# A change to a kernel

A Trainium2 kernel in Tile for eight cores. Each change is traced through the code before it is run; then its result is given, and at the end why.

## The inputs

From the reference program:

~~~python
kernel_name = 'mk_adaln_d1_jaxref_r4_6be65d'
~~~

The reference program's inputs, by name, type and shape, before any split over the cores:

~~~text
L0_attn_x: bfloat16 [2, 2048, 256]
L0_attn_Wq: bfloat16 [256, 256]
L0_attn_Wk: bfloat16 [256, 256]
L0_attn_Wv: bfloat16 [256, 256]
L0_attn_Wo: bfloat16 [256, 256]
L0_ffn_w1s: bfloat16 [256, 1024]
L0_ffn_w2s: bfloat16 [256, 1024]
L0_ffn_w3s: bfloat16 [1024, 256]
L0_ffn_W1: bfloat16 [8, 256, 1024]
L0_ffn_W2: bfloat16 [8, 256, 1024]
L0_ffn_W3: bfloat16 [8, 1024, 256]
L0_ffn_Wg: bfloat16 [256, 8]
L0_c: bfloat16 [2, 256]
L0_wmod: bfloat16 [256, 1536]
~~~

## The kernel

This version passes the check below.

~~~python
import numpy as np
import concourse.bass as bass
from concourse import mybir
from concourse.kernels.custom_comms.mesh import tile_mesh_allgather_device
F32 = mybir.dt.float32
F32R = mybir.dt.float32r
BF = mybir.dt.bfloat16
I32 = mybir.dt.int32
AF = mybir.ActivationFunctionType
OP = mybir.AluOpType
AX = mybir.AxisListType
PSUM = bass.MemoryType.PSUM
C = 112
NE = 8
WB = 6
SHIFT = 35.0
def input_shard_spec():
    return {"L0_c": ("core_a", None)}
def kernel(tc, ins, outs):
    nc = tc.nc
    V, A, G, T, SY = nc.vector, nc.scalar, nc.gpsimd, nc.tensor, nc.sync
    mm = T.matmul
    x_d = ins["L0_attn_x"][:, :, :].rearrange("b s d -> (b s) d")
    out_d = outs[0][:, :, :].rearrange("b s d -> (b s) d")
    pid = nc.partition_id()
    with (
        tc.tile_pool(name="const", bufs=1) as cp,
        tc.tile_pool(name="wts", bufs=1) as wp,
        tc.tile_pool(name="work", bufs=1) as kp,
        tc.tile_pool(name="ps", bufs=1, space=PSUM) as pp,
        tc.tile_pool(name="tmp", bufs=2) as at,
    ):
        def bank(i, shape, dtype=F32):
            return pp.tile(shape, dtype, name=f"b{i}", tag=f"b{i}", bufs=1)
        rot = {"m": 0, "s": 0}
        def mbank(shape, dtype=F32):
            rot["m"] += 1
            return bank(6 + rot["m"] % 2, shape, dtype)
        def sbank(shape, dtype=F32, n=5):
            rot["s"] += 1
            return bank(rot["s"] % n, shape, dtype)
        ak_cm = tc.tile_pool(name="akeep", bufs=1)
        ak = ak_cm.__enter__()
        xt = kp.tile([128, 5, 256], BF, name="xt")
        halo = ((pid * 4 + 31) % 32) * 128
        cT = cp.tile([128, 2], BF, name="cT")
        SY.dma_start(cT[:], ins["L0_c"][:, :].rearrange("o (k p) -> p (o k)", p=128))
        SY.dma_start(xt[:, 0, :], x_d[bass.ds(halo, 128), :])
        SY.dma_start(xt[:, 1:5, :], x_d[bass.ds(pid * 512, 512), :].rearrange("(n p) d -> p n d", p=128))
        wmod = ak.tile([128, 2, 1536], BF, name="wmod")
        wmod_d = ins["L0_wmod"][:, :].rearrange("(k p) d -> p k d", p=128)
        A.dma_start(wmod[:, :, 0:512], wmod_d[:, :, 0:512])
        wnat = {}
        for n in ("Wq", "Wk", "Wv"):
            wnat[n] = ak.tile([128, 2, 256], BF, name="nat" + n)
            (A if n != "Wv" else SY).dma_start(wnat[n][:], ins["L0_attn_" + n][:, :].rearrange("(k p) d -> p k d", p=128))
        flag_t = nc.inline_tensor(np.repeat(np.array([[0.0], [1], [1], [1], [0], [1], [1], [1]], np.float32), 128, 1))
        flag = cp.tile([128, 1], F32, name="flag")
        SY.dma_start(flag[:], flag_t[bass.ds(pid, 1), :].rearrange("a p -> p a"))
        wnat["Wo"] = ak.tile([128, 2, 256], BF, name="natWo")
        SY.dma_start(wnat["Wo"][:], ins["L0_attn_Wo"][:, :].rearrange("(k p) d -> p k d", p=128))
        SY.dma_start(wmod[:, :, 512:1536], wmod_d[:, :, 512:1536])
        wg = cp.tile([128, 2, 8], BF, name="wg")
        SY.dma_start(wg[:], ins["L0_ffn_Wg"][:, :].rearrange("(k p) e -> p k e", p=128))
        w1, w2, w3 = [], [], []
        def load_ffn(e):
            w1.append(wp.tile([128, 2, 1024], BF, name="w1", tag="w1", bufs=WB))
            w2.append(wp.tile([128, 2, 1024], BF, name="w2", tag="w2", bufs=WB))
            w3.append(wp.tile([128, 8, 256], BF, name="w3", tag="w3", bufs=WB))
            if e == 0:
                a, b, c = ins["L0_ffn_w1s"][:, :], ins["L0_ffn_w2s"][:, :], ins["L0_ffn_w3s"][:, :]
            else:
                a, b, c = (ins["L0_ffn_" + n][e - 1, :, :] for n in ("W1", "W2", "W3"))
            SY.dma_start(w1[e][:], a.rearrange("(k p) n -> p k n", p=128))
            SY.dma_start(w2[e][:], b.rearrange("(k p) n -> p k n", p=128))
            SY.dma_start(w3[e][:], c.rearrange("(k p) n -> p k n", p=128))
        ones = cp.tile([128, 128], F32, name="ones")
        V.memset(ones[:], 1.0)
        warm = cp.tile([128, 1], F32, name="warm")
        A.activation(warm[:], ones[:, 0:1], AF.Exp)
        identb = cp.tile([128, 128], BF, name="identb")
        G.affine_select(identb[:], ones[:], [[1, 128]], OP.is_equal, 0.0, base=0, channel_multiplier=-1)
        identf = cp.tile([128, 128], F32, name="identf")
        V.tensor_copy(identf[:], identb[:])
        pio = cp.tile([128, 2], I32, name="pio")
        G.iota(pio[:], [[0, 2]], base=0, channel_multiplier=1)
        V.tensor_scalar(pio[:], pio[:], 4, 1, OP.logical_shift_right, OP.bitwise_and)
        eo = cp.tile([128, 2], F32, name="eo")
        V.tensor_copy(eo[:, 1:2], pio[:, 1:2])
        V.tensor_scalar(eo[:, 0:1], pio[:, 0:1], -1.0, 1.0, OP.mult, OP.add)
        maskU = cp.tile([128, 2, 128], mybir.dt.int8, name="maskU")
        G.affine_select(maskU[:], ones[:].unsqueeze(1).to_broadcast([128, 2, 128]), [[0, 2], [-1, 128]], OP.is_gt, 0.0, base=0, channel_multiplier=1)
        nhalf = cp.tile([128, 5], F32, name="nhalf")
        G.memset(nhalf[:], -0.5)
        gbc = kp.tile([128, 2, 256], F32, name="gbc")
        mod8 = kp.tile([128, 8], F32, name="mod8")
        x2 = kp.tile([128, 4, 256], F32, name="x2")
        h2n = kp.tile([128, 4, 256], BF, name="h2n")
        h2Th = kp.tile([128, 2, 512], BF, name="h2Th")
        oh = kp.tile([128, 4, 8], BF, name="oh")
        S = kp.tile([128, 4, NE * C], BF, name="S")
        outt = kp.tile([128, 4, 256], BF, name="outt")
        slot = kp.tile([128, 4], F32, name="slot")
        posv = kp.tile([128, 4], F32, name="posv")
        rc = kp.tile([128, 4, 16], F32, name="rc")
        acts = kp.tile([128, 8, 512], BF, name="acts")
        V1 = ak.tile([128, 5, 16, 32], F32, name="V1")
        Dv = ak.tile([128, 4, 16, 32], F32, name="Dv")
        q_eo = ak.tile([128, 2, 4, 2, 128], F32, name="q_eo")
        kT = ak.tile([128, 2, 640], F32, name="kT")
        cf = cp.tile([128, 2], F32, name="cf")
        V.tensor_copy(cf[:], cT[:])
        ce = cp.tile([128, 2], F32, name="ce")
        A.activation(ce[:], cf[:], AF.Exp, scale=-1.0)
        V.tensor_scalar(ce[:], ce[:], 1.0, None, OP.add)
        sc = cp.tile([128, 2], F32, name="sc")
        V.reciprocal(ce[:], ce[:])
        V.tensor_tensor(sc[:], cf[:], ce[:], OP.mult)
        s3 = cp.tile([128, 2, 3], BF, name="s3")
        sr = cp.tile([128, 2], F32, name="sr")
        V.tensor_copy(s3[:, :, 0], sc[:])
        V.tensor_tensor(sr[:], sc[:], s3[:, :, 0], OP.subtract)
        V.tensor_copy(s3[:, :, 1], sr[:])
        V.tensor_tensor(sr[:], sr[:], s3[:, :, 1], OP.subtract)
        V.tensor_copy(s3[:, :, 2], sr[:])
        def mods(a0, ms):
            mps = mbank([128, 4, 3])
            for a, m in enumerate(ms):
                for fh in range(2):
                    for kh in range(2):
                        mm(mps[:, 2 * a + fh, :], wmod[:, kh, m * 256 + fh * 128 : m * 256 + fh * 128 + 128], s3[:, kh, :], start=kh == 0, stop=kh == 1)
            V.tensor_reduce(mod8[:, a0 : a0 + 4], mps[:], AX.X, OP.add)
            V.tensor_scalar(mod8[:, a0 + 2 : a0 + 4], mod8[:, a0 + 2 : a0 + 4], 1.0, None, OP.add)
        mods(0, (0, 1))
        SA, CA, SB, CB = (lambda k: mod8[:, 0 + k : 1 + k]), (lambda k: mod8[:, 2 + k : 3 + k]), (lambda k: mod8[:, 4 + k : 5 + k]), (lambda k: mod8[:, 6 + k : 7 + k])
        st = ak.tile([128, 5, 6], F32, name="st")
        mv = ak.tile([128, 5, 2], F32, name="mv")
        rs = ak.tile([128, 5], F32, name="rs")
        xn = ak.tile([128, 5, 256], F32, name="xn")
        def ln1(lo, hi):
            for i in range(lo, hi):
                V.bn_stats(st[:, i, :], xt[:, i, :])
                V.bn_aggr(mv[:, i, :], st[:, i, :])
            V.tensor_scalar(rs[:, lo:hi], mv[:, lo:hi, 1], 1e-5, None, OP.add)
            G.tensor_tensor(rs[:, lo:hi], rs[:, lo:hi], nhalf[:, lo:hi], OP.pow)
            for i in range(lo, hi):
                V.tensor_scalar(xn[:, i, :], xt[:, i, :], mv[:, i, 0:1], rs[:, i : i + 1], OP.subtract, OP.mult)
        WT = {}
        def wtrans(n):
            wps = mbank([128, 2, 256], BF)
            if n == "Wo":
                nat = ak.tile([128, 2, 256], BF, name="wop")
                for o2 in range(2):
                    for k in range(2):
                        ks = slice(k * 128, k * 128 + 128)
                        G.tensor_copy(nat[:, o2, ks].rearrange("p (r j d) -> p r j d", r=2, j=4), wnat[n][:, o2, ks].rearrange("p (j r d) -> p r j d", j=4, r=2))
            else:
                nat = wnat[n]
            for kh in range(2):
                for o2 in range(2):
                    src = nat[:, o2, kh * 128 : kh * 128 + 128]
                    T.transpose(wps[:, kh, o2 * 128 : o2 * 128 + 128], src, identb[:])
            WT[n] = kp.tile([128, 2, 256], BF, name="T" + n)
            A.copy(WT[n][:], wps[:])
        V.memset(V1[:, 1:5, :, 16:32], 1.0)
        def proj(lo, hi):
            n = (hi - lo) * 128
            hh = []
            for kh in range(2):
                hp = sbank([128, n])
                for i in range(lo, hi):
                    T.transpose(hp[:, (i - lo) * 128 : (i - lo) * 128 + 128], xn[:, i, kh * 128 : kh * 128 + 128], identf[:])
                hf = at.tile([128, n], F32, name="hf", tag="hf", bufs=4)
                hi_ = at.tile([128, n], BF, name="hi_", tag="hi_", bufs=4)
                lo_ = at.tile([128, n], BF, name="lo_", tag="lo_", bufs=4)
                A.activation(hf[:], hp[:], AF.Identity, bias=SA(kh), scale=CA(kh))
                A.copy(hi_[:], hf[:])
                V.tensor_tensor(lo_[:], hf[:], hi_[:], OP.subtract)
                hh += [(kh, hi_), (kh, lo_)]
            c0 = max(lo, 1)
            off = (c0 - lo) * 128
            for t in range(2):
                ps = sbank([128, n])
                for z, (kh, w) in enumerate(hh):
                    mm(ps[:], WT["Wk"][:, kh, t * 128 : t * 128 + 128], w[:], start=z == 0, stop=z == 3)
                A.copy(kT[:, t, lo * 128 : hi * 128], ps[:])
                ps = sbank([128, n - off])
                for z, (kh, w) in enumerate(hh):
                    mm(ps[:], WT["Wq"][:, kh, t * 128 : t * 128 + 128], w[:, off:n], start=z == 0, stop=z == 3)
                psv = ps[:].rearrange("p (c q) -> p c q", q=128)
                A.activation(q_eo[:, t, c0 - 1 : hi - 1, 0, :], psv, AF.Copy, scale=eo[:, 0:1])
                V.tensor_scalar(q_eo[:, t, c0 - 1 : hi - 1, 1, :], psv, eo[:, 1:2], None, OP.mult)
            for i in range(lo, hi):
                ps = sbank([128, 256])
                for z, (kh, w) in enumerate(hh):
                    mm(ps[:], w[:, (i - lo) * 128 : (i - lo) * 128 + 128], WT["Wv"][:, kh, :], start=z == 0, stop=z == 3)
                psv = ps[:].rearrange("p (h d) -> p h d", d=16)
                if i == 0:
                    V.tensor_scalar(V1[:, 0, :, 0:16], psv, flag[:, 0:1], None, OP.mult)
                    V.tensor_scalar(V1[:, 0, :, 16:32], ones[:, 0:16].unsqueeze(1).to_broadcast([128, 16, 16]), flag[:, 0:1], None, OP.mult)
                else:
                    A.copy(V1[:, i, :, 0:16], psv)
                    G.tensor_tensor(Dv[:, i - 1], V1[:, i], V1[:, i - 1], OP.subtract)
        OTs, P_ = {}, {}
        def scores(g):
            c, t = divmod(g, 2)
            Sb = [sbank([128, 2, 2, 128]) for _ in range(4)]
            for w in range(2):
                for j in range(4):
                    r = slice(32 * j, 32 * j + 32)
                    mm(Sb[j][:, w], kT[r, t, (c + w) * 128 : (c + w) * 128 + 128], q_eo[r, t, c], start=True, stop=True)
            P_[g] = []
            for jp in range(2):
                P = at.tile([128, 2, 2, 128], F32, name="P", tag="P", bufs=4)
                PL = at.tile([128, 2, 2, 128], F32, name="PL", tag="PL", bufs=4)
                for jj in range(2):
                    b = Sb[2 * jp + jj]
                    V.copy_predicated(b[:, 1], maskU[:], b[:, 0])
                    A.activation(P[:, jj], b[:, 1], AF.Exp, bias=-SHIFT, scale=0.25)
                G.affine_select(PL[:], P[:], [[0, 2], [0, 2], [1, 128]], OP.is_ge, 0.0, base=0, channel_multiplier=-1)
                P_[g].append((P, PL))
        def pv(g):
            c, t = divmod(g, 2)
            if t == 0:
                OTs[c] = bank(5, [128, 4, 128])
            OT = OTs[c]
            for par in range(2):
                for z in range(2):
                    for j in range(4):
                        h = 8 * t + 2 * j + par
                        P = P_[g][j // 2][z]
                        mm(OT[32 * j : 32 * j + 32, 2 * t + par, :], (V1, Dv)[z][:, c, h, :], P[:, j % 2, par, :], start=z == 0, stop=z == 1, tile_position=(0, 32 * j), skip_group_check=True)
        def post(c):
            OT = OTs[c]
            o32 = at.tile([128, 4, 128], F32, name="o32", tag="o32", bufs=2)
            A.copy(o32[:], OT[:])
            oT = mbank([128, 4, 4, 32])
            for u in range(4):
                T.transpose(oT[:, u], o32[:, u, :], identf[:])
            V.reciprocal(rc[:, c, :].rearrange("p (u j) -> p u j", u=4), oT[:, :, :, 16])
            on = at.tile([128, 16, 16], F32, name="on", tag="on", bufs=2)
            V.tensor_tensor(on[:], oT[:].rearrange("p u j d -> p (u j) d")[:, :, 0:16], rc[:, c, :].unsqueeze(2).to_broadcast([128, 16, 16]), OP.mult)
            oTT = mbank([128, 2, 128])
            for k in range(2):
                T.transpose(oTT[:, k, :], on[:].rearrange("p h d -> p (h d)")[:, k * 128 : k * 128 + 128], identf[:])
            onh = at.tile([128, 2, 128], BF, name="onh", tag="onh", bufs=2)
            onl = at.tile([128, 2, 128], BF, name="onl", tag="onl", bufs=2)
            A.copy(onh[:], oTT[:])
            V.tensor_tensor(onl[:], oTT[:], onh[:], OP.subtract)
            xp = mbank([128, 256])
            for z in range(4):
                mm(xp[:], (onh, onl)[z // 2][:, z % 2, :], WT["Wo"][:, z % 2, :], start=z == 0, stop=z == 3)
            xg = at.tile([128, 256], F32, name="xg", tag="xg", bufs=2)
            V.tensor_tensor(xg[:], xp[:], gbc[:, 0, :], OP.mult)
            V.tensor_tensor(x2[:, c, :], xg[:], xt[:, c + 1, :], OP.add)
            st2 = at.tile([128, 6], F32, name="st2", tag="st2", bufs=2)
            mv2 = at.tile([128, 2], F32, name="mv2", tag="mv2", bufs=2)
            r2 = at.tile([128, 1], F32, name="r2", tag="r2", bufs=2)
            V.bn_stats(st2[:], x2[:, c, :])
            V.bn_aggr(mv2[:], st2[:])
            V.tensor_scalar(r2[:], mv2[:, 1:2], 1e-5, None, OP.add)
            G.tensor_tensor(r2[:], r2[:], nhalf[:, 0:1], OP.pow)
            hn = at.tile([128, 256], F32, name="hn", tag="hn", bufs=2)
            V.tensor_scalar(hn[:], x2[:, c, :], mv2[:, 0:1], r2[:, 0:1], OP.subtract, OP.mult)
            G.tensor_copy(h2n[:, c, :], hn[:])
            tps = mbank([128, 2, 128])
            for kh in range(2):
                T.transpose(tps[:, kh, :], hn[:, kh * 128 : kh * 128 + 128], identf[:])
            hnT = at.tile([128, 2, 128], F32, name="hnT", tag="hnT", bufs=2)
            A.copy(hnT[:], tps[:])
            cs = slice(c * 128, c * 128 + 128)
            for kh in range(2):
                A.activation(h2Th[:, kh, cs], tps[:, kh, :], AF.Identity, bias=SB(kh), scale=CB(kh))
            lg = mbank([128, 8])
            for kh in range(2):
                mm(lg[:], hnT[:, kh, :], wgc[:, kh, :], start=kh == 0, stop=kh == 1)
            lgs = at.tile([128, 8], F32, name="lgs", tag="lgs", bufs=2)
            V.tensor_tensor(lgs[:], lg[:], lgb[:], OP.add)
            mx = at.tile([128, 8], F32, name="mx", tag="mx", bufs=2)
            mi = at.tile([128, 8], mybir.dt.uint32, name="mi", tag="mi", bufs=2)
            V.max(mx[:], lgs[:])
            V.max_index(mi[:], mx[:], lgs[:])
            mf = at.tile([128, 1], F32, name="mf", tag="mf", bufs=2)
            V.tensor_copy(mf[:], mi[:, 0:1])
            V.tensor_scalar(oh[:, c, :], iota8[:], mf[:, 0:1], None, OP.is_equal)
            pos = mbank([128, 8])
            for c2 in range(c + 1):
                mm(pos[:], Ub[:] if c2 == c else onesb[:], oh[:, c2, :], start=c2 == 0, stop=c2 == c)
            pj = at.tile([128, 8], F32, name="pj", tag="pj", bufs=2)
            V.scalar_tensor_tensor(pj[:], pos[:], 0.0, oh[:, c, :], OP.add, OP.mult, accum_out=posv[:, c : c + 1])
            V.scalar_tensor_tensor(slot[:, c : c + 1], mf[:], float(C), posv[:, c : c + 1], OP.mult, OP.add)
            V.tensor_scalar(S[:, c, :], iotar[:], slot[:, c : c + 1], None, OP.is_equal)
        ln1(0, 2)
        for n in ("Wk", "Wq", "Wv"):
            wtrans(n)
        proj(0, 2)
        scores(0)
        ln1(2, 5)
        proj(2, 4)
        pv(0)
        scores(1)
        wtrans("Wo")
        mods(4, (3, 4))
        gps = mbank([128, 2, 256])
        for a, m in enumerate((2, 5)):
            n = 0
            for kh in range(2):
                for i in range(3):
                    mm(gps[:, a, :], s3[:, kh, i : i + 1].to_broadcast([128, 128]), wmod[:, kh, m * 256 : m * 256 + 256], start=n == 0, stop=n == 5)
                    n += 1
        gm = ak.tile([128, 2, 256], F32, name="gm")
        A.activation(gm[:], gps[:], AF.Abs, scale=2.0)
        V.tensor_scalar(gbc[:], gps[:], 0.0, 0.5, OP.is_ge, OP.subtract)
        V.scalar_tensor_tensor(gbc[:], gm[:], 0.5, gbc[:], OP.max, OP.mult)
        wgf = cp.tile([128, 2, 8], F32, name="wgf")
        V.tensor_copy(wgf[:], wg[:])
        wgc = cp.tile([128, 2, 8], F32, name="wgc")
        lgb = cp.tile([128, 8], F32, name="lgb")
        lgp = mbank([128, 8])
        for kh in range(2):
            V.tensor_scalar(wgc[:, kh, :], wg[:, kh, :], CB(kh), None, OP.mult)
            mm(lgp[:], SB(kh).to_broadcast([128, 128]), wgf[:, kh, :], start=kh == 0, stop=kh == 1)
        V.tensor_copy(lgb[:], lgp[:])
        for e in range(9):
            load_ffn(e)
        Ub = cp.tile([128, 128], BF, name="Ub")
        G.affine_select(Ub[:], ones[:], [[1, 128]], OP.is_gt, 0.0, base=0, channel_multiplier=-1)
        onesb = cp.tile([128, 128], BF, name="onesb")
        G.memset(onesb[:], 1.0)
        iotar = cp.tile([128, NE * C], F32, name="iotar")
        G.iota(iotar[:], [[1, NE * C]], base=0, channel_multiplier=0, allow_small_or_imprecise_dtypes=True)
        iotap = cp.tile([128, NE], F32, name="iotap")
        G.iota(iotap[:], [[C, NE]], base=0, channel_multiplier=1, allow_small_or_imprecise_dtypes=True)
        iota8 = cp.tile([128, NE], F32, name="iota8")
        G.iota(iota8[:], [[1, NE]], base=0, channel_multiplier=0, allow_small_or_imprecise_dtypes=True)
        scores(2)
        pv(1)
        post(0)
        proj(4, 5)
        scores(3)
        pv(2)
        scores(4)
        pv(3)
        post(1)
        scores(5)
        pv(4)
        scores(6)
        pv(5)
        post(2)
        scores(7)
        pv(6)
        pv(7)
        post(3)
        def geglu(g_ps, u_ps, dst, shape):
            hg = at.tile(shape, BF, name="hg", tag="hg", bufs=3)
            A.activation(hg[:], g_ps, AF.Gelu)
            V.tensor_tensor(dst, hg[:], u_ps, OP.mult)
        for hf in range(2):
            cs = slice(256 * hf, 256 * hf + 256)
            for i in range(8):
                gu = sbank([128, 2, 256])
                for a, w in enumerate((w1, w2)):
                    for kh in range(2):
                        mm(gu[:, a, :], w[0][:, kh, i * 128 : i * 128 + 128], h2Th[:, kh, cs], start=kh == 0, stop=kh == 1)
                geglu(gu[:, 0, :], gu[:, 1, :], acts[:, i, cs], [128, 256])
        ak_cm.__exit__(None, None, None)
        with tc.tile_pool(name="ffn", bufs=1) as fk, tc.tile_pool(name="ffw", bufs=2) as fw:
            every = fk.tile([128, 8, 1024], BF, name="every")
            ST = fk.tile([128, NE, 512], BF, name="ST")
            xe = fk.tile([128, 2, NE, C], BF, name="xe")
            for hf in range(2):
                for kh in range(2):
                    gx = mbank([128, 4, C])
                    for c in range(4):
                        mm(gx[:], h2n[:, c, kh * 128 : kh * 128 + 128], S[:, c, hf * 4 * C : (hf + 1) * 4 * C], start=c == 0, stop=c == 3)
                    V.tensor_scalar(xe[:, kh, 4 * hf : 4 * hf + 4, :], gx[:], CB(kh), SB(kh), OP.mult, OP.add)
            acc = [bank(4 + i, [128, 2, 256]) for i in range(2)]
            for c in range(4):
                for i in range(8):
                    mm(acc[c // 2][:, c % 2, :], acts[:, i, c * 128 : c * 128 + 128], w3[0][:, i, :], start=(i == 0 and c % 2 == 0), stop=False, skip_group_check=True)
            sbc = mbank([128, 512])
            for c in range(4):
                mm(sbc[:, c * 128 : c * 128 + 128], slot[:, c : c + 1].to_broadcast([128, 128]), identf[:], start=True, stop=True)
            sbs = fk.tile([128, 512], F32, name="sbs")
            A.copy(sbs[:], sbc[:])
            acte = {}
            def gate_up(e):
                act = acte[e] = fw.tile([128, 8, C], BF, name="act", tag="act", bufs=2)
                for gi in range(2):
                    gp = sbank([128, 4, C], n=4)
                    up = sbank([128, 4, C], n=4)
                    for ps, w in ((gp, w1), (up, w2)):
                        for ii in range(4):
                            for kh in range(2):
                                i = 4 * gi + ii
                                mm(ps[:, ii, :], w[e + 1][:, kh, i * 128 : i * 128 + 128], xe[:, kh, e, :], start=kh == 0, stop=kh == 1)
                    geglu(gp[:], up[:], act[:, 4 * gi : 4 * gi + 4, :], [128, 4, C])
            def down(e):
                V.tensor_scalar(ST[:, e, :], sbs[:], iotap[:, e : e + 1], None, OP.is_equal)
                yp = mbank([C, 256])
                for i in range(8):
                    mm(yp[:], acte[e][:, i, :], w3[e + 1][:, i, :], start=i == 0, stop=i == 7)
                y = fw.tile([C, 256], BF, name="y", tag="y", bufs=2)
                A.copy(y[:], yp[:])
                for c in range(4):
                    mm(acc[c // 2][:, c % 2, :], ST[0:C, e, c * 128 : c * 128 + 128], y[:], start=False, stop=e == NE - 1, skip_group_check=True)
            gate_up(0)
            for e in range(1, NE):
                gate_up(e)
                down(e - 1)
            down(NE - 1)
            for c in range(4):
                t_ = fw.tile([128, 256], F32, name="t_", tag="t_", bufs=2)
                V.tensor_tensor(t_[:], acc[c // 2][:, c % 2, :], gbc[:, 1, :], OP.mult)
                V.tensor_tensor(outt[:, c, :], t_[:], x2[:, c, :], OP.add)
            tile_mesh_allgather_device(tc, every[:], outt[:].rearrange("p c d -> p (c d)"), "R p f -> S p R f", replica_groups=[list(range(8))])
            SY.dma_start(out_d.rearrange("(r c p) d -> p r c d", r=8, c=4), every[:].rearrange("p r (c d) -> p r c d", c=4))
~~~

## The check

Each version is built for the chip and then run in the instruction-level simulator with its race detector on. The run must end, and the outputs must be finite and agree with the reference within bounds. A version can fail by a data race, a semaphore race, a deadlock, NaN or inf, wrong values, a read of memory that it has not written, or a refusal by the build. The simulator fills memory that was never written with NaN and refuses most reads of bytes that still belong to an earlier tile. Tile gives a tile its slot at its first write; tiles of one tag take their slots in the order in which the code first writes them, while other ready work may be reordered; a deadlock over slots is found when the kernel is built.

## Change 1, to the kernel above

~~~diff
--- before.py
+++ after.py
@@ -13,6 +13,7 @@
 C = 112
 NE = 8
 WB = 6
+NWARM = 8
 SHIFT = 35.0
 def input_shard_spec():
     return {"L0_c": ("core_a", None)}
@@ -44,23 +45,24 @@
         xt = kp.tile([128, 5, 256], BF, name="xt")
         halo = ((pid * 4 + 31) % 32) * 128
         cT = cp.tile([128, 2], BF, name="cT")
-        SY.dma_start(cT[:], ins["L0_c"][:, :].rearrange("o (k p) -> p (o k)", p=128))
+        wmod = ak.tile([128, 2, 1536], BF, name="wmod")
+        wmod_d = ins["L0_wmod"][:, :].rearrange("(k p) d -> p k d", p=128)
+        flag = cp.tile([128, 1], F32, name="flag")
+        wg = cp.tile([128, 2, 8], BF, name="wg")
+        wnat = {n: ak.tile([128, 2, 256], BF, name="nat" + n) for n in ("Wq", "Wk", "Wv", "Wo")}
+        flag_t = nc.inline_tensor(np.repeat(np.array([[0.0], [1], [1], [1], [0], [1], [1], [1]], np.float32), 128, 1))
+        def load_w(eng, n):
+            eng.dma_start(wnat[n][:], ins["L0_attn_" + n][:, :].rearrange("(k p) d -> p k d", p=128))
+        A.dma_start(cT[:], ins["L0_c"][:, :].rearrange("o (k p) -> p (o k)", p=128))
+        A.dma_start(wmod[:, :, 0:512], wmod_d[:, :, 0:512])
         SY.dma_start(xt[:, 0, :], x_d[bass.ds(halo, 128), :])
         SY.dma_start(xt[:, 1:5, :], x_d[bass.ds(pid * 512, 512), :].rearrange("(n p) d -> p n d", p=128))
-        wmod = ak.tile([128, 2, 1536], BF, name="wmod")
-        wmod_d = ins["L0_wmod"][:, :].rearrange("(k p) d -> p k d", p=128)
-        A.dma_start(wmod[:, :, 0:512], wmod_d[:, :, 0:512])
-        wnat = {}
-        for n in ("Wq", "Wk", "Wv"):
-            wnat[n] = ak.tile([128, 2, 256], BF, name="nat" + n)
-            (A if n != "Wv" else SY).dma_start(wnat[n][:], ins["L0_attn_" + n][:, :].rearrange("(k p) d -> p k d", p=128))
-        flag_t = nc.inline_tensor(np.repeat(np.array([[0.0], [1], [1], [1], [0], [1], [1], [1]], np.float32), 128, 1))
-        flag = cp.tile([128, 1], F32, name="flag")
+        load_w(SY, "Wk")
+        load_w(SY, "Wq")
+        load_w(SY, "Wv")
         SY.dma_start(flag[:], flag_t[bass.ds(pid, 1), :].rearrange("a p -> p a"))
-        wnat["Wo"] = ak.tile([128, 2, 256], BF, name="natWo")
-        SY.dma_start(wnat["Wo"][:], ins["L0_attn_Wo"][:, :].rearrange("(k p) d -> p k d", p=128))
+        load_w(SY, "Wo")
         SY.dma_start(wmod[:, :, 512:1536], wmod_d[:, :, 512:1536])
-        wg = cp.tile([128, 2, 8], BF, name="wg")
         SY.dma_start(wg[:], ins["L0_ffn_Wg"][:, :].rearrange("(k p) e -> p k e", p=128))
         w1, w2, w3 = [], [], []
         def load_ffn(e):
@@ -74,24 +76,29 @@
             SY.dma_start(w1[e][:], a.rearrange("(k p) n -> p k n", p=128))
             SY.dma_start(w2[e][:], b.rearrange("(k p) n -> p k n", p=128))
             SY.dma_start(w3[e][:], c.rearrange("(k p) n -> p k n", p=128))
+        ET = mybir.EngineType
+        manual = tc.manual_schedule(engines={ET.PE, ET.Activation, ET.DVE, ET.Pool})
+        manual.__enter__()
         ones = cp.tile([128, 128], F32, name="ones")
         V.memset(ones[:], 1.0)
         warm = cp.tile([128, 1], F32, name="warm")
         A.activation(warm[:], ones[:, 0:1], AF.Exp)
+        wsrc = cp.tile([128, 512], BF, name="wsrc")
+        V.memset(wsrc[:], 0.0)
         identb = cp.tile([128, 128], BF, name="identb")
         G.affine_select(identb[:], ones[:], [[1, 128]], OP.is_equal, 0.0, base=0, channel_multiplier=-1)
         identf = cp.tile([128, 128], F32, name="identf")
-        V.tensor_copy(identf[:], identb[:])
+        G.affine_select(identf[:], ones[:], [[1, 128]], OP.is_equal, 0.0, base=0, channel_multiplier=-1)
         pio = cp.tile([128, 2], I32, name="pio")
         G.iota(pio[:], [[0, 2]], base=0, channel_multiplier=1)
         V.tensor_scalar(pio[:], pio[:], 4, 1, OP.logical_shift_right, OP.bitwise_and)
         eo = cp.tile([128, 2], F32, name="eo")
         V.tensor_copy(eo[:, 1:2], pio[:, 1:2])
         V.tensor_scalar(eo[:, 0:1], pio[:, 0:1], -1.0, 1.0, OP.mult, OP.add)
+        nhalf = cp.tile([128, 5], F32, name="nhalf")
+        G.memset(nhalf[:], -0.5)
         maskU = cp.tile([128, 2, 128], mybir.dt.int8, name="maskU")
         G.affine_select(maskU[:], ones[:].unsqueeze(1).to_broadcast([128, 2, 128]), [[0, 2], [-1, 128]], OP.is_gt, 0.0, base=0, channel_multiplier=1)
-        nhalf = cp.tile([128, 5], F32, name="nhalf")
-        G.memset(nhalf[:], -0.5)
         gbc = kp.tile([128, 2, 256], F32, name="gbc")
         mod8 = kp.tile([128, 8], F32, name="mod8")
         x2 = kp.tile([128, 4, 256], F32, name="x2")
@@ -108,6 +115,9 @@
         Dv = ak.tile([128, 4, 16, 32], F32, name="Dv")
         q_eo = ak.tile([128, 2, 4, 2, 128], F32, name="q_eo")
         kT = ak.tile([128, 2, 640], F32, name="kT")
+        wps = bank(4, [128, 512])
+        for _ in range(NWARM):
+            mm(wps[:], wsrc[:, 0:128], wsrc[:], start=True, stop=True)
         cf = cp.tile([128, 2], F32, name="cf")
         V.tensor_copy(cf[:], cT[:])
         ce = cp.tile([128, 2], F32, name="ce")
@@ -123,31 +133,29 @@
         V.tensor_copy(s3[:, :, 1], sr[:])
         V.tensor_tensor(sr[:], sr[:], s3[:, :, 1], OP.subtract)
         V.tensor_copy(s3[:, :, 2], sr[:])
-        def mods(a0, ms):
-            mps = mbank([128, 4, 3])
+        def mods(a0, ms, mps):
             for a, m in enumerate(ms):
                 for fh in range(2):
                     for kh in range(2):
                         mm(mps[:, 2 * a + fh, :], wmod[:, kh, m * 256 + fh * 128 : m * 256 + fh * 128 + 128], s3[:, kh, :], start=kh == 0, stop=kh == 1)
             V.tensor_reduce(mod8[:, a0 : a0 + 4], mps[:], AX.X, OP.add)
             V.tensor_scalar(mod8[:, a0 + 2 : a0 + 4], mod8[:, a0 + 2 : a0 + 4], 1.0, None, OP.add)
-        mods(0, (0, 1))
         SA, CA, SB, CB = (lambda k: mod8[:, 0 + k : 1 + k]), (lambda k: mod8[:, 2 + k : 3 + k]), (lambda k: mod8[:, 4 + k : 5 + k]), (lambda k: mod8[:, 6 + k : 7 + k])
         st = ak.tile([128, 5, 6], F32, name="st")
         mv = ak.tile([128, 5, 2], F32, name="mv")
         rs = ak.tile([128, 5], F32, name="rs")
         xn = ak.tile([128, 5, 256], F32, name="xn")
-        def ln1(lo, hi):
+        def ln1a(lo, hi):
             for i in range(lo, hi):
                 V.bn_stats(st[:, i, :], xt[:, i, :])
                 V.bn_aggr(mv[:, i, :], st[:, i, :])
             V.tensor_scalar(rs[:, lo:hi], mv[:, lo:hi, 1], 1e-5, None, OP.add)
             G.tensor_tensor(rs[:, lo:hi], rs[:, lo:hi], nhalf[:, lo:hi], OP.pow)
+        def ln1b(lo, hi):
             for i in range(lo, hi):
                 V.tensor_scalar(xn[:, i, :], xt[:, i, :], mv[:, i, 0:1], rs[:, i : i + 1], OP.subtract, OP.mult)
         WT = {}
-        def wtrans(n):
-            wps = mbank([128, 2, 256], BF)
+        def wtrans(n, wps, eng):
             if n == "Wo":
                 nat = ak.tile([128, 2, 256], BF, name="wop")
                 for o2 in range(2):
@@ -158,57 +166,57 @@
                 nat = wnat[n]
             for kh in range(2):
                 for o2 in range(2):
-                    src = nat[:, o2, kh * 128 : kh * 128 + 128]
-                    T.transpose(wps[:, kh, o2 * 128 : o2 * 128 + 128], src, identb[:])
+                    T.transpose(wps[:, kh, o2 * 128 : o2 * 128 + 128], nat[:, o2, kh * 128 : kh * 128 + 128], identb[:])
             WT[n] = kp.tile([128, 2, 256], BF, name="T" + n)
-            A.copy(WT[n][:], wps[:])
-        V.memset(V1[:, 1:5, :, 16:32], 1.0)
-        def proj(lo, hi):
+            (A.copy if eng is A else eng.tensor_copy)(WT[n][:], wps[:])
+        hl = {}
+        def hT(lo, hi, hps):
             n = (hi - lo) * 128
-            hh = []
+            hf = at.tile([128, 2, n], F32, name="hf", tag="hf", bufs=2)
+            hh = at.tile([128, 2, n], BF, name="hh", tag="hh", bufs=2)
+            hlo = at.tile([128, 2, n], BF, name="hlo", tag="hlo", bufs=2)
             for kh in range(2):
-                hp = sbank([128, n])
                 for i in range(lo, hi):
-                    T.transpose(hp[:, (i - lo) * 128 : (i - lo) * 128 + 128], xn[:, i, kh * 128 : kh * 128 + 128], identf[:])
-                hf = at.tile([128, n], F32, name="hf", tag="hf", bufs=4)
-                hi_ = at.tile([128, n], BF, name="hi_", tag="hi_", bufs=4)
-                lo_ = at.tile([128, n], BF, name="lo_", tag="lo_", bufs=4)
-                A.activation(hf[:], hp[:], AF.Identity, bias=SA(kh), scale=CA(kh))
-                A.copy(hi_[:], hf[:])
-                V.tensor_tensor(lo_[:], hf[:], hi_[:], OP.subtract)
-                hh += [(kh, hi_), (kh, lo_)]
+                    T.transpose(hps[kh][:, (i - lo) * 128 : (i - lo) * 128 + 128], xn[:, i, kh * 128 : kh * 128 + 128], identf[:])
+            A.activation(hf[:, 0], hps[0], AF.Identity, bias=SA(0), scale=CA(0))
+            V.tensor_scalar(hf[:, 1], hps[1], CA(1), SA(1), OP.mult, OP.add)
+            G.tensor_copy(hh[:, 0], hf[:, 0])
+            A.copy(hh[:, 1], hf[:, 1])
+            V.tensor_tensor(hlo[:, 0], hf[:, 0], hh[:, 0], OP.subtract)
+            V.tensor_tensor(hlo[:, 1], hf[:, 1], hh[:, 1], OP.subtract)
+            hl[lo] = [(0, hh[:, 0]), (1, hh[:, 1]), (0, hlo[:, 0]), (1, hlo[:, 1])]
+        def kq(lo, hi, t, ps):
+            n = (hi - lo) * 128
+            for a, nm in enumerate(("Wk", "Wq")):
+                for z, (kh, w) in enumerate(hl[lo]):
+                    mm(ps[:, a, :], WT[nm][:, kh, t * 128 : t * 128 + 128], w, start=z == 0, stop=z == 3)
             c0 = max(lo, 1)
-            off = (c0 - lo) * 128
-            for t in range(2):
-                ps = sbank([128, n])
-                for z, (kh, w) in enumerate(hh):
-                    mm(ps[:], WT["Wk"][:, kh, t * 128 : t * 128 + 128], w[:], start=z == 0, stop=z == 3)
-                A.copy(kT[:, t, lo * 128 : hi * 128], ps[:])
-                ps = sbank([128, n - off])
-                for z, (kh, w) in enumerate(hh):
-                    mm(ps[:], WT["Wq"][:, kh, t * 128 : t * 128 + 128], w[:, off:n], start=z == 0, stop=z == 3)
-                psv = ps[:].rearrange("p (c q) -> p c q", q=128)
-                A.activation(q_eo[:, t, c0 - 1 : hi - 1, 0, :], psv, AF.Copy, scale=eo[:, 0:1])
-                V.tensor_scalar(q_eo[:, t, c0 - 1 : hi - 1, 1, :], psv, eo[:, 1:2], None, OP.mult)
+            A.copy(kT[:, t, lo * 128 : hi * 128], ps[:, 0, :])
+            psv = ps[:, 1, (c0 - lo) * 128 :].rearrange("p (c q) -> p c q", q=128)
+            A.activation(q_eo[:, t, c0 - 1 : hi - 1, 0, :], psv, AF.Copy, scale=eo[:, 0:1])
+            V.tensor_scalar(q_eo[:, t, c0 - 1 : hi - 1, 1, :], psv, eo[:, 1:2], None, OP.mult)
+        def vproj(lo, hi, ps):
             for i in range(lo, hi):
-                ps = sbank([128, 256])
-                for z, (kh, w) in enumerate(hh):
-                    mm(ps[:], w[:, (i - lo) * 128 : (i - lo) * 128 + 128], WT["Wv"][:, kh, :], start=z == 0, stop=z == 3)
-                psv = ps[:].rearrange("p (h d) -> p h d", d=16)
+                for z, (kh, w) in enumerate(hl[lo]):
+                    mm(ps[:, i - lo, :], w[:, (i - lo) * 128 : (i - lo) * 128 + 128], WT["Wv"][:, kh, :], start=z == 0, stop=z == 3)
+            for i in range(lo, hi):
+                psv = ps[:, i - lo, :].rearrange("p (h d) -> p h d", d=16)
                 if i == 0:
-                    V.tensor_scalar(V1[:, 0, :, 0:16], psv, flag[:, 0:1], None, OP.mult)
-                    V.tensor_scalar(V1[:, 0, :, 16:32], ones[:, 0:16].unsqueeze(1).to_broadcast([128, 16, 16]), flag[:, 0:1], None, OP.mult)
+                    A.activation(V1[:, 0, :, 0:16], psv, AF.Copy, scale=flag[:, 0:1])
                 else:
                     A.copy(V1[:, i, :, 0:16], psv)
-                    G.tensor_tensor(Dv[:, i - 1], V1[:, i], V1[:, i - 1], OP.subtract)
-        OTs, P_ = {}, {}
+                    G.tensor_tensor(Dv[:, i - 1, :, 0:16], V1[:, i, :, 0:16], V1[:, i - 1, :, 0:16], OP.subtract)
+        OTs, P_, Sc, ch = {}, {}, {}, {}
+        order = (0, 1, 2, 3, 4)
         def scores(g):
             c, t = divmod(g, 2)
-            Sb = [sbank([128, 2, 2, 128]) for _ in range(4)]
+            Sb = Sc[g] = [bank(order[(4 * g + j) % 5], [128, 2, 2, 128]) for j in range(4)]
             for w in range(2):
                 for j in range(4):
                     r = slice(32 * j, 32 * j + 32)
                     mm(Sb[j][:, w], kT[r, t, (c + w) * 128 : (c + w) * 128 + 128], q_eo[r, t, c], start=True, stop=True)
+        def soft(g):
+            Sb = Sc.pop(g)
             P_[g] = []
             for jp in range(2):
                 P = at.tile([128, 2, 2, 128], F32, name="P", tag="P", bufs=4)
@@ -224,84 +232,162 @@
             if t == 0:
                 OTs[c] = bank(5, [128, 4, 128])
             OT = OTs[c]
-            for par in range(2):
-                for z in range(2):
+            for z in range(2):
+                for par in range(2):
                     for j in range(4):
                         h = 8 * t + 2 * j + par
                         P = P_[g][j // 2][z]
                         mm(OT[32 * j : 32 * j + 32, 2 * t + par, :], (V1, Dv)[z][:, c, h, :], P[:, j % 2, par, :], start=z == 0, stop=z == 1, tile_position=(0, 32 * j), skip_group_check=True)
-        def post(c):
-            OT = OTs[c]
-            o32 = at.tile([128, 4, 128], F32, name="o32", tag="o32", bufs=2)
-            A.copy(o32[:], OT[:])
-            oT = mbank([128, 4, 4, 32])
+        def stA1(c):
+            o32 = ch[c, "o32"] = at.tile([128, 4, 128], F32, name="o32", tag="o32", bufs=2)
+            A.copy(o32[:], OTs[c][:])
+        def stA2(c):
+            oT = ch[c, "oT"] = mbank([128, 4, 4, 32])
             for u in range(4):
-                T.transpose(oT[:, u], o32[:, u, :], identf[:])
+                T.transpose(oT[:, u], ch[c, "o32"][:, u, :], identf[:])
+        def stA3(c):
+            oT = ch[c, "oT"]
             V.reciprocal(rc[:, c, :].rearrange("p (u j) -> p u j", u=4), oT[:, :, :, 16])
-            on = at.tile([128, 16, 16], F32, name="on", tag="on", bufs=2)
+            on = ch[c, "on"] = at.tile([128, 16, 16], F32, name="on", tag="on", bufs=2)
             V.tensor_tensor(on[:], oT[:].rearrange("p u j d -> p (u j) d")[:, :, 0:16], rc[:, c, :].unsqueeze(2).to_broadcast([128, 16, 16]), OP.mult)
-            oTT = mbank([128, 2, 128])
+        def stA4(c):
+            oTT = ch[c, "oTT"] = mbank([128, 2, 128])
             for k in range(2):
-                T.transpose(oTT[:, k, :], on[:].rearrange("p h d -> p (h d)")[:, k * 128 : k * 128 + 128], identf[:])
+                T.transpose(oTT[:, k, :], ch[c, "on"][:].rearrange("p h d -> p (h d)")[:, k * 128 : k * 128 + 128], identf[:])
+        def stB1(c):
             onh = at.tile([128, 2, 128], BF, name="onh", tag="onh", bufs=2)
             onl = at.tile([128, 2, 128], BF, name="onl", tag="onl", bufs=2)
-            A.copy(onh[:], oTT[:])
-            V.tensor_tensor(onl[:], oTT[:], onh[:], OP.subtract)
-            xp = mbank([128, 256])
+            A.copy(onh[:], ch[c, "oTT"][:])
+            V.tensor_tensor(onl[:], ch[c, "oTT"][:], onh[:], OP.subtract)
+            ch[c, "ohl"] = (onh, onl)
+        def stB2(c):
+            xp = ch[c, "xp"] = mbank([128, 256])
             for z in range(4):
-                mm(xp[:], (onh, onl)[z // 2][:, z % 2, :], WT["Wo"][:, z % 2, :], start=z == 0, stop=z == 3)
+                mm(xp[:], ch[c, "ohl"][z // 2][:, z % 2, :], WT["Wo"][:, z % 2, :], start=z == 0, stop=z == 3)
+        def stB3(c):
             xg = at.tile([128, 256], F32, name="xg", tag="xg", bufs=2)
-            V.tensor_tensor(xg[:], xp[:], gbc[:, 0, :], OP.mult)
+            V.tensor_tensor(xg[:], ch[c, "xp"][:], gbc[:, 0, :], OP.mult)
             V.tensor_tensor(x2[:, c, :], xg[:], xt[:, c + 1, :], OP.add)
             st2 = at.tile([128, 6], F32, name="st2", tag="st2", bufs=2)
-            mv2 = at.tile([128, 2], F32, name="mv2", tag="mv2", bufs=2)
-            r2 = at.tile([128, 1], F32, name="r2", tag="r2", bufs=2)
+            mv2 = ch[c, "mv2"] = at.tile([128, 2], F32, name="mv2", tag="mv2", bufs=2)
+            r2 = ch[c, "r2"] = at.tile([128, 1], F32, name="r2", tag="r2", bufs=2)
             V.bn_stats(st2[:], x2[:, c, :])
             V.bn_aggr(mv2[:], st2[:])
             V.tensor_scalar(r2[:], mv2[:, 1:2], 1e-5, None, OP.add)
             G.tensor_tensor(r2[:], r2[:], nhalf[:, 0:1], OP.pow)
-            hn = at.tile([128, 256], F32, name="hn", tag="hn", bufs=2)
-            V.tensor_scalar(hn[:], x2[:, c, :], mv2[:, 0:1], r2[:, 0:1], OP.subtract, OP.mult)
+        def stC1(c):
+            hn = ch[c, "hn"] = at.tile([128, 256], F32, name="hn", tag="hn", bufs=2)
+            V.tensor_scalar(hn[:], x2[:, c, :], ch[c, "mv2"][:, 0:1], ch[c, "r2"][:, 0:1], OP.subtract, OP.mult)
             G.tensor_copy(h2n[:, c, :], hn[:])
-            tps = mbank([128, 2, 128])
+        def stC2(c):
+            tps = ch[c, "tps"] = mbank([128, 2, 128])
             for kh in range(2):
-                T.transpose(tps[:, kh, :], hn[:, kh * 128 : kh * 128 + 128], identf[:])
-            hnT = at.tile([128, 2, 128], F32, name="hnT", tag="hnT", bufs=2)
+                T.transpose(tps[:, kh, :], ch[c, "hn"][:, kh * 128 : kh * 128 + 128], identf[:])
+        def stC3(c):
+            hnT = ch[c, "hnT"] = at.tile([128, 2, 128], F32, name="hnT", tag="hnT", bufs=2)
+            tps = ch[c, "tps"]
             A.copy(hnT[:], tps[:])
             cs = slice(c * 128, c * 128 + 128)
             for kh in range(2):
                 A.activation(h2Th[:, kh, cs], tps[:, kh, :], AF.Identity, bias=SB(kh), scale=CB(kh))
-            lg = mbank([128, 8])
+        def stC4(c):
+            lg = ch[c, "lg"] = mbank([128, 8])
             for kh in range(2):
-                mm(lg[:], hnT[:, kh, :], wgc[:, kh, :], start=kh == 0, stop=kh == 1)
+                mm(lg[:], ch[c, "hnT"][:, kh, :], wgc[:, kh, :], start=kh == 0, stop=kh == 1)
+        def stD1(c):
             lgs = at.tile([128, 8], F32, name="lgs", tag="lgs", bufs=2)
-            V.tensor_tensor(lgs[:], lg[:], lgb[:], OP.add)
+            V.tensor_tensor(lgs[:], ch[c, "lg"][:], lgb[:], OP.add)
             mx = at.tile([128, 8], F32, name="mx", tag="mx", bufs=2)
             mi = at.tile([128, 8], mybir.dt.uint32, name="mi", tag="mi", bufs=2)
             V.max(mx[:], lgs[:])
             V.max_index(mi[:], mx[:], lgs[:])
-            mf = at.tile([128, 1], F32, name="mf", tag="mf", bufs=2)
+            mf = ch[c, "mf"] = at.tile([128, 1], F32, name="mf", tag="mf", bufs=2)
             V.tensor_copy(mf[:], mi[:, 0:1])
             V.tensor_scalar(oh[:, c, :], iota8[:], mf[:, 0:1], None, OP.is_equal)
-            pos = mbank([128, 8])
+        def stD2(c):
+            pos = ch[c, "pos"] = mbank([128, 8])
             for c2 in range(c + 1):
                 mm(pos[:], Ub[:] if c2 == c else onesb[:], oh[:, c2, :], start=c2 == 0, stop=c2 == c)
+        def stD3(c):
             pj = at.tile([128, 8], F32, name="pj", tag="pj", bufs=2)
-            V.scalar_tensor_tensor(pj[:], pos[:], 0.0, oh[:, c, :], OP.add, OP.mult, accum_out=posv[:, c : c + 1])
-            V.scalar_tensor_tensor(slot[:, c : c + 1], mf[:], float(C), posv[:, c : c + 1], OP.mult, OP.add)
+            V.scalar_tensor_tensor(pj[:], ch[c, "pos"][:], 0.0, oh[:, c, :], OP.add, OP.mult, accum_out=posv[:, c : c + 1])
+            V.scalar_tensor_tensor(slot[:, c : c + 1], ch[c, "mf"][:], float(C), posv[:, c : c + 1], OP.mult, OP.add)
+        def buildS(c):
             V.tensor_scalar(S[:, c, :], iotar[:], slot[:, c : c + 1], None, OP.is_equal)
-        ln1(0, 2)
-        for n in ("Wk", "Wq", "Wv"):
-            wtrans(n)
-        proj(0, 2)
+        def step(g, mid=lambda: None):
+            c, t = divmod(g, 2)
+            nxt = g + 1 < 8
+            if t == 0:
+                a, b = c - 1, c - 2
+                if a >= 0:
+                    stA1(a)
+                if nxt:
+                    scores(g + 1)
+                if b >= 0:
+                    stC1(b)
+                    stC2(b)
+                if a >= 0:
+                    stA2(a)
+                if nxt:
+                    soft(g + 1)
+                mid()
+                if a >= 0:
+                    stA3(a)
+                if b >= 0:
+                    stC3(b)
+                pv(g)
+                if a >= 0:
+                    stA4(a)
+                if b >= 0:
+                    stC4(b)
+            else:
+                a, b = c - 1, c - 2
+                if a >= 0:
+                    stB1(a)
+                if nxt:
+                    scores(g + 1)
+                if b >= 0:
+                    stD1(b)
+                if a >= 0:
+                    stB2(a)
+                if nxt:
+                    soft(g + 1)
+                mid()
+                if a >= 0:
+                    stB3(a)
+                pv(g)
+                if b >= 0:
+                    stD2(b)
+                    stD3(b)
+        ln1a(0, 2)
+        mods(0, (0, 1), bank(5, [128, 4, 3]))
+        ln1b(0, 2)
+        wtrans("Wk", bank(6, [128, 2, 256], BF), A)
+        wtrans("Wq", bank(7, [128, 2, 256], BF), A)
+        hT(0, 2, [bank(i, [128, 256])[:] for i in range(2)])
+        wtrans("Wv", bank(5, [128, 2, 256], BF), A)
+        kq(0, 2, 0, bank(4, [128, 2, 256]))
         scores(0)
-        ln1(2, 5)
-        proj(2, 4)
-        pv(0)
-        scores(1)
-        wtrans("Wo")
-        mods(4, (3, 4))
-        gps = mbank([128, 2, 256])
+        kq(0, 2, 1, bank(4, [128, 2, 256]))
+        soft(0)
+        V.memset(V1[:, 1:5, :, 16:32], 1.0)
+        V.tensor_scalar(V1[:, 0, :, 16:32], ones[:, 0:16].unsqueeze(1).to_broadcast([128, 16, 16]), flag[:, 0:1], None, OP.mult)
+        G.memset(Dv[:, 1:4, :, 16:32], 0.0)
+        G.tensor_tensor(Dv[:, 0, :, 16:32], V1[:, 1, :, 16:32], V1[:, 0, :, 16:32], OP.subtract)
+        vproj(0, 2, bank(6, [128, 2, 256]))
+        ln1a(2, 5)
+        ln1b(2, 4)
+        def hpB():
+            hp = bank(7, [128, 2, 256])
+            hT(2, 4, [hp[:, k] for k in range(2)])
+        step(0, hpB)
+        kq(2, 4, 0, bank(6, [128, 2, 256]))
+        kq(2, 4, 1, bank(7, [128, 2, 256]))
+        vproj(2, 4, bank(6, [128, 2, 256]))
+        step(1)
+        wtrans("Wo", bank(7, [128, 2, 256], BF), A)
+        mods(4, (3, 4), bank(6, [128, 4, 3]))
+        gps = bank(7, [128, 2, 256])
         for a, m in enumerate((2, 5)):
             n = 0
             for kh in range(2):
@@ -316,7 +402,7 @@
         V.tensor_copy(wgf[:], wg[:])
         wgc = cp.tile([128, 2, 8], F32, name="wgc")
         lgb = cp.tile([128, 8], F32, name="lgb")
-        lgp = mbank([128, 8])
+        lgp = bank(6, [128, 8])
         for kh in range(2):
             V.tensor_scalar(wgc[:, kh, :], wg[:, kh, :], CB(kh), None, OP.mult)
             mm(lgp[:], SB(kh).to_broadcast([128, 128]), wgf[:, kh, :], start=kh == 0, stop=kh == 1)
@@ -333,36 +419,38 @@
         G.iota(iotap[:], [[C, NE]], base=0, channel_multiplier=1, allow_small_or_imprecise_dtypes=True)
         iota8 = cp.tile([128, NE], F32, name="iota8")
         G.iota(iota8[:], [[1, NE]], base=0, channel_multiplier=0, allow_small_or_imprecise_dtypes=True)
-        scores(2)
-        pv(1)
-        post(0)
-        proj(4, 5)
-        scores(3)
-        pv(2)
-        scores(4)
-        pv(3)
-        post(1)
-        scores(5)
-        pv(4)
-        scores(6)
-        pv(5)
-        post(2)
-        scores(7)
-        pv(6)
-        pv(7)
-        post(3)
+        step(2)
+        ln1b(4, 5)
+        hp = bank(7, [128, 2, 128])
+        hT(4, 5, [hp[:, k] for k in range(2)])
+        for t in range(2):
+            kq(4, 5, t, bank(6, [128, 2, 128]))
+        vproj(4, 5, bank(7, [128, 1, 256]))
+        for g in range(3, 8):
+            step(g)
+        manual.__exit__(None, None, None)
+        for f in (stA1, stA2, stA3, stA4):
+            f(3)
+        for f in (stC1, stC2, stC3, stC4):
+            f(2)
+        for f in (stB1, stB2, stB3, stC1, stC2, stC3, stC4):
+            f(3)
+        for c in range(2, 4):
+            for f in (stD1, stD2, stD3):
+                f(c)
+        for c in range(4):
+            buildS(c)
         def geglu(g_ps, u_ps, dst, shape):
             hg = at.tile(shape, BF, name="hg", tag="hg", bufs=3)
             A.activation(hg[:], g_ps, AF.Gelu)
             V.tensor_tensor(dst, hg[:], u_ps, OP.mult)
-        for hf in range(2):
-            cs = slice(256 * hf, 256 * hf + 256)
+        for lo, hi in ((0, 256), (256, 512)):
             for i in range(8):
-                gu = sbank([128, 2, 256])
+                gu = sbank([128, 2, hi - lo], n=4)
                 for a, w in enumerate((w1, w2)):
                     for kh in range(2):
-                        mm(gu[:, a, :], w[0][:, kh, i * 128 : i * 128 + 128], h2Th[:, kh, cs], start=kh == 0, stop=kh == 1)
-                geglu(gu[:, 0, :], gu[:, 1, :], acts[:, i, cs], [128, 256])
+                        mm(gu[:, a, :], w[0][:, kh, i * 128 : i * 128 + 128], h2Th[:, kh, lo:hi], start=kh == 0, stop=kh == 1)
+                geglu(gu[:, 0, :], gu[:, 1, :], acts[:, i, lo:hi], [128, hi - lo])
         ak_cm.__exit__(None, None, None)
         with tc.tile_pool(name="ffn", bufs=1) as fk, tc.tile_pool(name="ffw", bufs=2) as fw:
             every = fk.tile([128, 8, 1024], BF, name="every")
~~~

### Trace

1. The diff, hunk by hunk:
- `NWARM = 8` is added.
- Loads are regrouped. `cT` and `wmod[:, :, 0:512]` go on A, the rest on SY, with `Wk`, `Wq`, `Wv` and `Wo` through `load_w`.
- `tc.manual_schedule(engines={PE, Activation, DVE, Pool})` is entered before `ones` and left after `step(7)`.
- `wsrc` is new. `identf` is made by Pool from `ones`. `nhalf` moves ahead of `maskU`.
- Eight warm matmuls write bank 4.
- `mods`, `wtrans`, `hT`, `kq` and `vproj` take their banks as arguments. `hf`, `hh` and `hlo` become [128, 2, n] with bufs=2.
- `Dv` is split. Columns 0:16 come from `vproj`, columns 16:32 from a memset and one subtract.
- `scores` is split into `scores` and `soft`, over banks 0..4.
- `pv` swaps its loops, so z is now outside par.
- `post` is split into stA1 to stD3 and `buildS`. Tiles are passed through `ch`, with PSUM from `mbank`.
- `step(g)` interleaves these pieces, and the driver sequence is rewritten.
- The first FFN loop uses n=4 banks.

2. Loads and constants. Who writes each byte before its first read? `wsrc` is memset before the warm matmuls. `ones` is memset before the Pool selects. `wnat["Wo"]` is filled by `load_w(SY, "Wo")` before `wtrans("Wo")`. `flag` is loaded before the memory-building lines for `V1[:, 0]`. Every operand has a writer ahead of it. `wsrc` adds only 1 KiB per partition.

3. Warm matmuls. Bank 4 is written and never read. Its next user is `kq(0, 2, 0, bank(4, ...))` on the same engine, later in order, so the slot is free by then.

4. First chunk, banks in order. `mods` uses 5, Wk uses 6, Wq uses 7, `hT(0,2)` uses 0 and 1, Wv uses 5, kq t=0 uses 4. `scores(0)` takes `order[(0 + j) % 5]` = 0,1,2,3; banks 0 and 1 were drained by the activation and the tensor_scalar in `hT`, written earlier. kq t=1 takes 4 after the t=0 copies. `vproj(0,2)` takes 6 after Wk's copy. Each drain precedes the next use in program order.

5. `kq` shapes. `ps` is [128,2,256] fp32 = 2048 bytes, one bank. Group a=0 finishes z=3 before a=1 starts, so clearing the written-bits loses nothing. `ps[:, 1, 128:]` is one 128-column chunk and goes to `q_eo[:, t, 0:1]`. For (4,5), n=128 and c0-1=3, hi-1=4. The shapes agree.

6. `hT(2,4)` keeps both kh halves in bank 7. ACT reads one half while DVE reads the other. Could they collide? Tile serializes two engines on one bank of one tensor, so no race follows.

7. P and PL slots, bufs=4. `soft(0)` takes two of each, `soft(1)` two more in step 0. `soft(2)` in step 1 needs the first pair, released by `pv(0)` at the end of step 0. In the middle, `soft(5)` in step 4 needs group 3's pair, released by `pv(3)` in step 3. Last, `soft(7)` in step 6 needs group 5's, released in step 5. This order holds.

8. Bank 5. `pv(2)` in step 2 first writes the new OT. The old one is read by `stA1(0)`, the first line of step 2, so the slot can be freed.

9. Banks 6 and 7 with two allocators. Does the explicit `bank(6)`/`bank(7)` agree with the rotation in `mbank`? No `mbank` call is left before step 2, so `rot["m"]` is 0 there. Step 2 has c=1, t=0, a=0, b=-1. `stA2(0)` makes rot 1 and takes 6 + 1 = bank 7 for `oT`. `stA3(0)` reads it. `stA4(0)` makes rot 2 and takes bank 6 for `oTT`, written by the PE transposes. Step 2 ends with `oTT` unread.

10. Who reads `oTT`? Only `stB1(0)`: `A.copy(onh[:], ch[c, "oTT"][:])` and the subtract on V. `stB1(a)` sits in the odd branch, so it runs in step 3, first called by `for g in range(3, 8): step(g)`.

11. Between the two stand `hp = bank(7, [128, 2, 128])`, which is free after `stA3(0)`, and then `kq(4, 5, t, bank(6, [128, 2, 128]))`. Its first matmul is the first write of a new tile with tag `b6` and bufs=1. The slot is still held by `oTT`, whose release depends on all its accessors, `stB1(0)` included.

12. Could ACT and DVE run `stB1(0)` early and free the bank? `manual` is still open; it names PE, Activation and DVE, and by its name keeps them in written order. ACT has `A.copy(kT[:, t, 512:640], ps[:, 0, :])` from `kq(4,5,0)` ahead of `A.copy(onh...)`. That kT copy waits for the PE matmul, the PE matmul waits for bank 6, and bank 6 waits for the onh copy behind the kT copy. DVE is the same: the second `q_eo` write from `kq` precedes the `onl` subtract. The cycle is closed and depends on no timing. In the passing version `post(0)` finished every one of its banks before `proj(4, 5)`, and scheduling was free.

13. `pv` loops. For one quadrant j: z=0 par=0 starts, z=0 par=1 starts, then z=1 par=0 accumulates. Both par regions lie in bank 5 on the same 32 partitions. By the Trainium skill's PSUM page, a `first_mm` clears the bits of the whole 2 KiB bank on the quadrants written. So par=1's start clears par=0's bits, and z=1 par=0 overwrites with `Dv`·PL alone. `skip_group_check=True` keeps that from being checked.

14. What does that give? `G.memset(Dv[:, 1:4, :, 16:32], 0.0)` makes par=0's denominator 0 for c ≥ 1, and the subtract into `Dv[:, 0, :, 16:32]` does so for c=0 where flag is 1. `V.reciprocal` of 0 is then inf. This is a second, certain fault, but a run-time one.

15. After the manual region, `stA1..4(3)`, `stC(2)` and the rest rotate banks 6 and 7 with free scheduling. Nothing there alters the findings.

16. Ranking. The cycle over tag `b6` between `stA4(0)`, `kq(4,5,0)` and `stB1(0)` is met while the kernel is built, since slots are assigned then. The lost partial sum, with inf behind it, would show only in a run. The forecast is a deadlock over bank 6 at build time. The remaining doubt is how strictly `manual_schedule` holds the order, as its code is not printed. Were it loose, inf would be the failure.

Verdict before the run: it deadlocks (chance of passing: 2 in 100).

### Result

The version deadlocked.

~~~text
concourse.bass_interp.DeadlockException: Deadlock detected!
Tile w1_559 (needed by I-562, InstDMACopy from kernel.py::76) is waiting for a slot of tag 'w1' (without tag= or offset=, a tile's tag is its name) of pool 'wts' (bufs=6); all of that tag's slots are held by w1_523, w1_529, w1_535, w1_541, w1_547, w1_553.
Tile w2_560 (needed by I-563, InstDMACopy from kernel.py::77) is waiting for a slot of tag 'w2' (without tag= or offset=, a tile's tag is its name) of pool 'wts' (bufs=6); all of that tag's slots are held by w2_524, w2_530, w2_536, w2_542, w2_548, w2_554.
Tile w3_561 (needed by I-564, InstDMACopy from kernel.py::78) is waiting for a slot of tag 'w3' (without tag= or offset=, a tile's tag is its name) of pool 'wts' (bufs=6); all of that tag's slots are held by w3_525, w3_531, w3_537, w3_543, w3_549, w3_555.
Tile b6_656 (needed by I-657, InstMatmult from kernel.py::192) is waiting for a slot of tag 'b6' (without tag= or offset=, a tile's tag is its name) of pool 'ps' (bufs=1); all of that tag's slots are held by b6_640.
If the tiles on a line above must be live at the same time, raise bufs= for their tag or give some of them another tag.
Core 0, ins I-568, InstDMACopy from kernel.py::76 deadlocked waiting for instruction I-562, InstDMACopy from kernel.py::76 to start in instruction I-568
Core 0, ins I-569, InstDMACopy from kernel.py::77 deadlocked waiting for instruction I-563, InstDMACopy from kernel.py::77 to start in instruction I-569
Core 0, ins I-570, InstDMACopy from kernel.py::78 deadlocked waiting for instruction I-564, InstDMACopy from kernel.py::78 to start in instruction I-570
Core 0, ins I-574, InstDMACopy from kernel.py::76 deadlocked waiting for instruction I-568, InstDMACopy from kernel.py::76 to start in instruction I-574
Core 0, ins I-575, InstDMACopy from kernel.py::77 deadlocked waiting for instruction I-569, InstDMACopy from kernel.py::77 to start in instruction I-575
[cut]
~~~

## Trying a fix

Steps 9 to 12 found it: `b6_640` is `oTT` from `stA4(0)`, and `b6_656`, needed by I-657 at line 192, is the first tile of `kq(4, 5, ...)`. The `w1`, `w2` and `w3` waits follow from the stall. Steps 13 and 14 found the second fault, mended too.

~~~diff
--- before.py
+++ after.py
@@ -238,5 +238,5 @@
                         h = 8 * t + 2 * j + par
                         P = P_[g][j // 2][z]
-                        mm(OT[32 * j : 32 * j + 32, 2 * t + par, :], (V1, Dv)[z][:, c, h, :], P[:, j % 2, par, :], start=z == 0, stop=z == 1, tile_position=(0, 32 * j), skip_group_check=True)
+                        mm(OT[32 * j : 32 * j + 32, 2 * t + par, :], (V1, Dv)[z][:, c, h, :], P[:, j % 2, par, :], start=z == 0 and par == 0, stop=z == 1, tile_position=(0, 32 * j), skip_group_check=True)
         def stA1(c):
             o32 = ch[c, "o32"] = at.tile([128, 4, 128], F32, name="o32", tag="o32", bufs=2)
@@ -425,5 +425,5 @@
         hT(4, 5, [hp[:, k] for k in range(2)])
         for t in range(2):
-            kq(4, 5, t, bank(6, [128, 2, 128]))
+            kq(4, 5, t, bank(7, [128, 2, 128]))
         vproj(4, 5, bank(7, [128, 1, 256]))
         for g in range(3, 8):
~~~

Bank 7 passes from `hp` through both `kq` tiles to `vproj`, each drained by earlier-written ACT and DVE lines, so `oTT` keeps bank 6 until `stB1(0)`. Later rotations in steps 3 to 7 close no cycle. In `pv` one start per quadrant and t clears the bits; par 1 then overwrites and both Dv products add, as with `acc`. The remaining risk is the free tail, where `lg` of chunk 2 needs `stB1(3)` moved ahead. Chance of passing: 82 in 100.

The patched version passed the check.

The pass confirms that with `kq(4, 5, ...)` on bank 7 the build completes, and that the values hold; no chip ran it. The patch cures both faults and keeps the change's z-outer order. It gives up an overlap: `vproj(4, 5, ...)` now waits for the second `kq` tile's readers. By the code the block could instead stand after `step(3)`, since `scores(6)` first needs it; that placing was not run. Neither hunk was tested alone.

## Why change 1 failed

The message shows that a tile of a full tag waits for a slot; Tile frees one only after all the accessors of the tile that holds it. Before the change, `proj(4, 5)` took its PSUM tiles from `sbank`, that is banks 0 to 4, so it never waited for bank 6; `post(0)` also wrote all its reads ahead of it, and scheduling was free. For `pv`, the Trainium skill's PSUM page gives the rule of the bank-wide clear; z used to run inside par, so each sum closed before the next start.

On a chip. The build stops while the instructions are being ordered, so no program exists and nothing reaches a chip.

The trace in hindsight. The forecast was right, and steps 9 to 12 decided it. Step 12 guessed from the name that `manual_schedule` keeps written order, since its code is not printed; the reported wait fits that and largely settles the doubt of step 16.

The second fault of steps 13 and 14 follows from the bank-wide clear by `first_mm`, but it was never run without the first, so inf from it stays unshown.

To carry over. When a stage is split so that a PSUM tile written in one step is read in the next, under a fixed engine order, list every new tile between the two that needs the slot it holds, and check that the pending read does not stand, on its own engine, behind an instruction that depends on such a tile. When loops around accumulating matmuls are swapped, check that no start falls inside another open sum of the same bank and quadrant.
